# A change to a kernel

A Trainium2 kernel in raw Bass. Each change is traced through the code before it is run; then its result is given, and at the end why.

## The inputs

The reference program's inputs, by name, type and shape:

~~~text
L0_attn_x: float32 [2, 1024, 128]
L0_attn_W_q: float32 [128, 128]
L0_attn_W_k: float32 [128, 128]
L0_attn_W_v: float32 [128, 128]
L0_attn_W_o: float32 [128, 128]
L0_ffn_ln_gamma: float32 [128]
L0_ffn_ln_beta: float32 [128]
L0_ffn_fc1_q: int32 [128, 512]
L0_ffn_fc1_scales: float32 [1, 512]
L0_ffn_fc1_bias: float32 [512]
L0_ffn_fc2_q: int32 [512, 128]
L0_ffn_fc2_scales: float32 [4, 128]
L0_ffn_fc2_bias: float32 [128]
L1_attn_ln_gamma: float32 [128]
L1_attn_ln_beta: float32 [128]
L1_attn_Wq: float32 [128, 128]
L1_attn_bq: float32 [128]
L1_attn_Wk: float32 [128, 128]
L1_attn_bk: float32 [128]
L1_attn_Wv: float32 [128, 128]
L1_attn_bv: float32 [128]
L1_attn_Wo: float32 [128, 128]
L1_attn_bo: float32 [128]
L1_attn_mu: float32 [1, 1, 1, 1]
L1_ffn_w_gate: int32 [384, 128]
L1_ffn_w_up: int32 [384, 128]
L1_ffn_w_down: int32 [128, 384]
L2_attn_norm1_g: float32 [128]
L2_attn_norm1_b: float32 [128]
L2_attn_qkv_w: float32 [384, 128]
L2_attn_proj_w: float32 [128, 128]
L2_attn_proj_b: float32 [128]
L2_attn_norm2_g: float32 [128]
L2_attn_norm2_b: float32 [128]
L2_attn_fc1_w: float32 [512, 128]
L2_attn_fc1_b: float32 [512]
L2_attn_fc2_w: float32 [128, 512]
L2_attn_fc2_b: float32 [128]
L2_ffn_gate_w: float32 [16, 128]
L2_ffn_gate_bias: float32 [16]
L2_ffn_gate_proj: float32 [16, 176, 128]
L2_ffn_up_proj: float32 [16, 176, 128]
L2_ffn_down_proj: float32 [16, 128, 176]
L2_ffn_shared_gate_w: float32 [352, 128]
L2_ffn_shared_up_w: float32 [352, 128]
L2_ffn_shared_down_w: float32 [128, 352]
L3_attn_Wq: float32 [128, 128]
L3_attn_bq: float32 [128]
L3_attn_Wk: float32 [128, 128]
L3_attn_bk: float32 [128]
L3_attn_Wv: float32 [128, 128]
L3_attn_bv: float32 [128]
L3_attn_Wo: float32 [128, 128]
L3_attn_bo: float32 [128]
L3_ffn_Wr: float32 [128, 8]
L3_ffn_br: float32 [8]
L3_ffn_W1: float32 [8, 128, 512]
L3_ffn_b1: float32 [8, 512]
L3_ffn_W2: float32 [8, 512, 128]
L3_ffn_b2: float32 [8, 128]
~~~

## The kernel

This version passes the check below. Parts that the changes do not touch are left out, as marked.

~~~python
import concourse.bass as bass
from concourse import mybir
from contextlib import ExitStack
F32 = mybir.dt.float32
BF16 = mybir.dt.bfloat16
F32R = mybir.dt.float32r
I32 = mybir.dt.int32
ALU = mybir.AluOpType
ACT = mybir.ActivationFunctionType
AX = mybir.AxisListType
P = 128
D = 128
# ... lines 13 to 17 left out
NC = TOK // CH
# ... lines 19 to 24 left out
QH = S // CH
# ... lines 26 to 42 left out
E3, F3 = 8, 512
# ... lines 44 to 51 left out
def sandwich(nc, x, w, cols, rows, rope, fc1q, fc2q, s2row, l1int, l2fc, r2w, r2b, moe2,
             r3b, moe3a, moe3b, consts, out):
    ctx = ExitStack()
    with ctx:
# ... lines 56 to 62 left out
        with nc.sbuf_tensor("SHARED", [P, NARENA + TOK], F32) as shared:
            pass
        ROUNDED = [(a, b, sb(f"ROUNDED{a}", [P, b - a], F32R)) for a, b in zip(PIECES, PIECES[1:])]
# ... lines 66 to 97 left out
        def bank(i, a=0, b=CH):
            return PS[:, i * CH + a:i * CH + b]
# ... lines 100 to 114 left out
        def rounded(at, n):
            a, b, piece = [x for x in ROUNDED if x[0] <= at < x[1]][0]
            assert at + n <= b
            return piece[:, at - a:at - a + n]
# ... lines 119 to 154 left out
        y_ready = sem("y_ready")
# ... lines 156 to 168 left out
        class Edge:
            def __init__(self, name, slot=None, y=None, y_at=(4, 5, 6, 7), t_at=(0, 1, 0, 1), add=None,
                         inner=False, turn=True, eps2=None, keep=False, scale=1.0, bias=None, split=False,
                         pool_apply=()):
                self.name, self.slot, self.y, self.y_at, self.t_at = name, slot, y, y_at, t_at
                self.add, self.inner, self.turn, self.eps2, self.keep = add, inner, turn, eps2, keep
                self.scale, self.bias, self.split, self.pool_apply = scale, bias, split, pool_apply
                self.norm_y = slot is not None
            def stream(self):
                return XH if self.inner else X
            def count(self, c, counted):
                return sum(counted(edges[n]) for n, k in ORDER[:ORDER.index((self.name, c)) + 1])
            def n_y(self, c):
                return self.count(c, lambda e: e.norm_y)
            def n_x(self, c):
                return self.count(c, lambda e: e.turn)
            def n_keep(self, c):
                return self.count(c, lambda e: e.keep)
            def n_scale(self, c):
                return sum(edges[n].turn and k not in edges[n].pool_apply
                           for n, k in ORDER[:ORDER.index((self.name, c)) + 1])
            def y_tile(self, t):
                if self.add is not None:
                    return tile(XH, t)
                return bank(self.y_at[t // TPC], t % TPC * D, t % TPC * D + D)
            def wait_y(self, eng, c):
                eng.wait_ge(self.y, c + 1 if self.inner else self.n_y(c))
# ... lines 196 to 199 left out
        def four(c):
            return slice(c * TPC, c * TPC + TPC)
# ... lines 202 to 208 left out
        def dve_y(dve, own, e, c):
            e.wait_y(dve, c)
            if e.add is not None:
                own.wait()
                own.link(dve.scalar_tensor_tensor(out=chunk(XH, c), in0=bank(e.y_at[c]), scalar=e.add,
                                                  in1=chunk(XH, c), op0=ALU.mult, op1=ALU.add))
            dve_stats(dve, own, STY, MVY[:, e.slot], e.y_tile, c).then_inc(y_var, 1)
        def dve_x(dve, own, e, c):
# ... lines 217 to 223 left out
            elif e.inner:
                e.wait_y(dve, c)
                own.wait()
                own.link(dve.tensor_tensor(chunk(XH, c), chunk(XH, c), bank(e.y_at[c]), ALU.add))
# ... lines 228 to 244 left out
        def dve_edge(dve, own, e, before=lambda c: None):
# ... lines 246 to 259 left out
        def pool_x(own, e, c):
# ... lines 261 to 266 left out
            if c in e.pool_apply:
# ... lines 268 to 285 left out
        def act_apply(act, e, c):
            act.wait_ge(x_scale, e.n_scale(c))
            for t in tiles(c):
                ins = act.activation(tile(XN, t), tile(e.stream(), t), ACT.Identity, scale=RSX[:, t:t + 1],
                                     bias=NBX[:, t:t + 1])
            ins.then_inc(xn_ready, 1)
        def act_turned(act, e, c):
            act.wait_ge(xt_ready, e.n_x(c))
            src = bank(e.t_at[c])
            if e.split:
# ... lines 296 to 302 left out
        def act_edge(act, e):
            for s in range(NC + 1):
                if s < NC:
                    act_apply(act, e, s)
                if 0 <= s - 1 < NC:
                    act_turned(act, e, s - 1)
        def act_rolled(act, e, stage):
            act_apply(act, e, 0)
            for c in range(NC):
                act_turned(act, e, c)
                if c + 1 < NC:
                    act_apply(act, e, c + 1)
                stage(c)
        def pe_turn_x(pe, e, c):
            pe.wait_ge(xn_ready, e.n_x(c))
            for t in tiles(c):
                ins = pe.transpose(bank(e.t_at[c], t % TPC * D, t % TPC * D + D), tile(XN, t), ident[:, :])
# ... lines 320 to 326 left out
        A = {}
        def sems(L, names):
            for nm in names.split():
# ... lines 330 to 349 left out
        def pool_bias_rows(own):
            pool = own.eng
            pool.wait_ge(c_in, 48)
            for n, (src, rest, dst) in enumerate(((RWS, RW1, RW0), (RW1, RWS, RB[:, :]))):
# ... lines 354 to 383 left out
        def pe_qkv0(pe):
# ... lines 385 to 387 left out
            for c in range(NC):
# ... lines 389 to 396 left out
                for m, name in enumerate(("q0", "qs0", "k0", "ks0")):
# ... lines 398 to 404 left out
        def dve_rope(dve, L, i0, i1):
            for i in range(i0, i1):
                c, m = divmod(i, 2)
                pos = slice((c % QH) * CH, (c % QH) * CH + CH)
# ... lines 409 to 490 left out
        def sp_stack_second(sp, L):
            sp.wait_ge(A[L, "part2"], 2 * NC)
            for dst, parts in QK_ROWS:
                m = 0 if dst is qx else 1
                for t, part in enumerate(parts):
# ... lines 496 to 527 left out
        def pe_y(pe, t, pairs, bias, at=4 * CH, ready=None):
# ... lines 529 to 531 left out
            for n, (a, b) in enumerate(pairs):
                ins = pe.matmul(dst, a, b, start=bias is None and n == 0,
                                stop=n == len(pairs) - 1 and (bias is None or t % TPC == TPC - 1))
            if t % TPC == TPC - 1:
                ins.then_inc(ready or y_ready, 1)
        def act_attention_end(act, L, at, chunks=(2, 3)):
# ... lines 538 to 543 left out
        MAXES = [(0, 0), (6, 1), (2, 0), (7, 1), (6, 0), (5, 0), (5, 1), (4, 1), (4, 0), (7, 0), (3, 0), (1, 0)]
# ... lines 545 to 550 left out
        def max_cols(j):
            qt, hi = MAXES[j]
            return (qt + 1) * P - CH if hi else min(CH, (qt + 1) * P)
# ... lines 554 to 567 left out
        def pe_max(pe, slots, m):
            g, u = divmod(m, NMAX)
# ... lines 570 to 573 left out
            j, p = divmod(u, 2)
            qt, hi = MAXES[j]
            n = max_cols(j)
            diag = qt // TPC == hi
# ... lines 578 to 580 left out
            for x in range(2):
                r = slice(64 * x, 64 * x + ROWS)
                ins = pe.matmul(PS[:, slot(k, x):slot(k, x) + n], q[r, p, qt * P:qt * P + P],
                                key[r, p, hi * CH:hi * CH + n], start=True, stop=not diag)
            for half in range(2 if diag else 0):
                at = n - P + half * 64
                for x in range(2):
                    r = slice(64 * x, 64 * x + 64)
# ... lines 589 to 591 left out
        def dve_max(dve, slots, m):
            g, u = divmod(m, NMAX)
            if g >= NG:
                return
            j, p = divmod(u, 2)
            qt, hi = MAXES[j]
            k = slots.take()
            dve.wait_ge(A[0, "a_mm"], k + 1)
            dst = NMH[g % 2][:, 2 * p:2 * p + 2, qt - TPC:qt - TPC + 1] if hi else NM[g % 2][:, 2 * p:2 * p + 2, qt:qt + 1]
# ... lines 601 to 638 left out
        def pe_scores(pe, g, s, p):
# ... lines 640 to 642 left out
            for x in range(2):
                n = HG * (NSTEP * g + s) + 2 * p + x
                at = RING0[n % 3]
                r = slice(64 * x, 64 * x + ROWS + SHIFT0)
# ... lines 647 to 650 left out
                r = slice(64 * x, 64 * x + 64)
# ... lines 652 to 665 left out
        def pe_weighted(pe, t, part):
            g, s = divmod(t, NSTEP)
# ... lines 668 to 685 left out
        def act_out0(act, n):
            g, qh = divmod(n, QH)
# ... lines 688 to 709 left out
        def turn_due(m):
            g, u = divmod(m, NMAX)
# ... lines 712 to 730 left out
        def dve_beside_attend0(dve, own, g, s):
# ... lines 732 to 745 left out
            if g == 7 and s in (9, 10):
                c = s - 9
                dve.wait_ge(xt_ready, e.n_x(c))
                dve.tensor_scalar(chunk(hT, c), bank(e.t_at[c]), e.scale, e.bias, ALU.mult, ALU.add).then_inc(h_ready, 1)
# ... lines 750 to 844 left out
        NTH = {tile: v for v, tile in enumerate(SCORED)}
        GATES = [(n // 2, j) for n, j in SCORED if n % 2]
        SLOT = {tile: w for w, tile in enumerate(GATES)}
        def pe_tile(pe, n, j):
# ... lines 849 to 856 left out
            for f in range(a, b):
                kt, h = divmod(f, HG)
                r = slice(64 * (h % 2), 64 * (h % 2) + rows)
# ... lines 860 to 1067 left out
        MG = arena(3584, R2 * P)
        MU = arena(6784, R2 * P)
        MD = arena(9984, R2 * P)
        WB5 = [arena(13184 + CH * i, CH) for i in range(3)] + [arena(32256, CH)]
        M3A = arena(14784, E3 * F3)
        M3B = arena(18880, E3 * F3)
        WB7 = [arena(14208, CH), arena(32256, CH), arena(22976, CH)]
        SEM7 = (2, 3, 0)
        MGH, MUH = rounded(14784, R2 * P), rounded(14784 + R2 * P, R2 * P)
        MDH = rounded(0, R2 * P)
        MGL, MUL, MDL = [rounded(3584 + R2 * P * i, R2 * P) for i in range(3)]
        M3AH, M3BH = rounded(3584, E3 * F3), rounded(3584 + E3 * F3, E3 * F3)
        M3AL, M3BL = rounded(14784, E3 * F3), rounded(14784 + E3 * F3, E3 * F3)
# ... lines 1081 to 1093 left out
        def sp_late(sp):
# ... lines 1095 to 1103 left out
            for part, e0, e1 in ((3, 0, 2), (4, 2, 4), (5, 4, E3)):
                k = slice(e0 * F3, e1 * F3)
                gm = SHARED5 - (-e1 * F3 // P)
                um = SHARED5 - (-(18880 - 17984 + e1 * F3) // P)
                early.setdefault(min(gm, R2) if part < 5 else R2, []).append(("gm", part, M3A[:, k], moe3a[:, k]))
                early.setdefault(min(um, R2), []).append(("um", part, M3B[:, k], moe3b[:, k]))
# ... lines 1110 to 1143 left out
        def pe_ffn_unit(pe, n, w1, u):
            if u >= 2:
                pe.wait_ge(A[n, "f_act"], u - 1)
            c, m = divmod(u, 4)
            pe.matmul(bank(FB[n][u % 2]), w1[:, m * P:m * P + P], chunk(hT, c), start=True, stop=True)\
              .then_inc(A[n, "f_mm"], 1)
        def pe_ffn_down(pe, n, w2, hid, bias, c):
            pe.wait_ge(A[n, "f_act"], 4 * c + 4)
            for i in range(TPC):
                pe_y(pe, TPC * c + i, [(hid[c % 2][:, m, i * P:i * P + P], w2[:, m * D:m * D + D])
                                       for m in range(4)], bias)
        def act_ffn(act, n, c, hid, func, scale, bias):
            if c >= 2:
                act.wait_ge(y_ready, YB[n] + c - 1)
            for u in range(4 * c, 4 * c + 4):
                act_ffn_unit(act, n, u, hid, func, scale, bias)
        def act_ffn_unit(act, n, u, hid, func, scale, bias):
            c, m = divmod(u, 4)
# ... lines 1162 to 1174 left out
        def pe_glu_gate(pe, n):
            c, m = divmod(n, M3)
# ... lines 1177 to 1181 left out
        def pe_glu_up(pe, n):
            c, m = divmod(n, M3)
# ... lines 1184 to 1197 left out
        def dve_glu(dve, n):
            c, m = divmod(n, M3)
            dve.wait_ge(A[3, "sg"], n + 1)
            dve.wait_ge(A[3, "mm"], n + 1)
            if m == 0 and c >= 2:
                dve.wait_ge(y_ready, YB[3] + c - 1)
# ... lines 1204 to 1458 left out
        def act_first_between(act):
# ... lines 1460 to 1472 left out
            act_apply(act, e1, 2)
            act_turned(act, e1, 2)
            act_apply(act, e1, 3)
            act.wait_ge(y_ready, YB[1] + 1)
# ... lines 1477 to 1481 left out
            act_apply(act, e2, 0)
            act.wait_ge(y_ready, YB[1] + 2)
            silu(12)
            silu(13)
            act_apply(act, e2, 1)
# ... lines 1487 to 1504 left out
            act_apply(act, e2, 2)
# ... lines 1506 to 1510 left out
            act_apply(act, e2, 3)
            act_turned(act, e2, 3)
        def act_between(act):
# ... lines 1514 to 1524 left out
            act_apply(act, e3, 2)
# ... lines 1526 to 1528 left out
            act_apply(act, e3, 3)
# ... lines 1530 to 1532 left out
            act_apply(act, e4, 0)
# ... lines 1534 to 1536 left out
            act_apply(act, e4, 1)
# ... lines 1538 to 1544 left out
            act_apply(act, e4, 2)
            act_apply(act, e4, 3)
# ... lines 1547 to 1556 left out
            act_apply(act, e4b, 0)
            act_turned(act, e4b, 0)
            act_apply(act, e4b, 1)
# ... lines 1560 to 1566 left out
            act_apply(act, e4b, 2)
            gelu(4)
            act_apply(act, e4b, 3)
# ... lines 1570 to 1573 left out
            act.wait_ge(y_ready, YB[4] + 1)
            gelu(8)
            act_apply(act, e5, 0)
# ... lines 1577 to 1580 left out
            act.wait_ge(y_ready, YB[4] + 2)
# ... lines 1582 to 1584 left out
            act_apply(act, e5, 1)
# ... lines 1586 to 1741 left out
        def owners(r):
            k = ORDER5[r]
            cuts = [(e, max(k * P, e * I2), min(k * P + P, e * I2 + I2)) for e in range(E2)]
            return [(e, slice(a - k * P, z - k * P)) for e, a, z in cuts if a < z]
# ... lines 1746 to 1749 left out
        def sp_weights5(sp, c, r):
            n = weighted(R2 * c + r)
            slot = n % len(WB5)
            if n >= len(WB5):
                k, j = divmod(n - len(WB5), R2 - SHARED5)
# ... lines 1755 to 1758 left out
        def weights_landed5(c, r):
            n = weighted(R2 * c + r)
            done = [(k, j) for k in range(NC) for j in range(SHARED5, R2)][0:n + 1]
            return n % len(WB5), 16 * sum(len(owners(j)) for m, (k, j) in enumerate(done) if m % len(WB5) == n % len(WB5))
# ... lines 1763 to 1772 left out
        def dve_route5_a(dve, own, b):
            top1, top2, low, best, gs, gr = G5
            pair = CMP5[0].rearrange("p t g k -> p (t g k)")
            hi, lo = [pair[:, 64 * i:64 * i + 64].rearrange("p (n j) -> p n j", j=2) for i in range(2)]
# ... lines 1777 to 1781 left out
            dve.tensor_tensor(hi, v[:, :, 0:2], v[:, :, 2:4], ALU.max)
            own.link(dve.tensor_tensor(lo, v[:, :, 0:2], v[:, :, 2:4], ALU.min))
            dve.tensor_tensor(flat[0], hi[:, :, 0], hi[:, :, 1], ALU.max)
            dve.tensor_tensor(flat[1], hi[:, :, 0], hi[:, :, 1], ALU.min)
            own.link(dve.tensor_tensor(flat[2], lo[:, :, 0], lo[:, :, 1], ALU.max))
# ... lines 1787 to 1827 left out
        for nm in ("htl", "w", "w_own", "gm", "um", "sg", "t", "p", "hi", "h", "dm", "ot"):
# ... lines 1829 to 1837 left out
        def pool_split_weights(pool, stage, n, raw, hi, rest):
            pool.tensor_copy(hi, raw).then_inc(A[stage, "w_own"], 1)
            pool.wait_ge(A[stage, "w_own"], n + 1)
            pool.tensor_tensor(rest, raw, hi.bitcast(F32), ALU.subtract).then_inc(A[stage, "w"], 1)
# ... lines 1842 to 1846 left out
        W5 = {piece: n for n, piece in enumerate(SPLITS5)}
        def weighted(i):
            c, r = divmod(i, R2)
            return (R2 - SHARED5) * c + max(0, r - SHARED5)
        def pool_split5(pool, m, k):
            raw, hi, rest = dict(g=(MG, MGH, MGL), u=(MU, MUH, MUL), d=(MD, MDH, MDL))[m]
            at = slice(k * RP * P, (k + 1) * RP * P)
            pool_split_weights(pool, 5, W5[m, k], raw[:, at], hi[:, at], rest[:, at])
# ... lines 1855 to 1871 left out
        def pe_turn_y(pe, e, c, src, ready, n):
            pe.wait_ge(ready, n)
            for t in tiles(c):
                ins = pe.transpose(bank(e.y_at[c], t % TPC * D, t % TPC * D + D), tile(src, t), ident[:, :])
            ins.then_inc(y_ready, 1)
# ... lines 1877 to 1881 left out
        def gate5(eng, i):
            c, r = divmod(i, R2)
# ... lines 1884 to 1887 left out
        def pe_moe5(pe):
            def down(i):
                c, r = divmod(i, R2)
                pe.wait_ge(A[5, "hi"], i + 1)
# ... lines 1892 to 1897 left out
                k = slice(ORDER5[r] * D, ORDER5[r] * D + D)
                pe_hidden_parts(pe, bank(5), (MDH[:, k], MDL[:, k]), (HD5[i % LAG5], HL5[i % LAG5]),
                                r == 0, r == R2 - 1, A[5, "h"], i + 1).then_inc(A[5, "dm"], 1)
            def gate(i):
                c, r = divmod(i, R2)
                k = slice(ORDER5[r] * P, ORDER5[r] * P + P)
# ... lines 1904 to 1911 left out
            for i in range(N5):
                c, r = divmod(i, R2)
                x = (chunk(hR, c), chunk(HTL[5], c))
                k = slice(ORDER5[r] * P, ORDER5[r] * P + P)
# ... lines 1916 to 1973 left out
        def act_moe5(act):
            def upper(i):
# ... lines 1976 to 1978 left out
                act.activation(HD5[i % LAG5], up_bank5(i), ACT.Copy).then_inc(A[5, "hi"], 1)
# ... lines 1980 to 1990 left out
            for i in range(N5):
                c, r = divmod(i, R2)
# ... lines 1993 to 2001 left out
        def act_beside_moe5(act, c, r):
            if c == 0 and r == 0:
                act_turn_weights5(act, 0)
            if c == 0 and r == 3:
                act_apply(act, edges[5], 2)
            if c == 0 and r == 4:
                act_apply(act, edges[5], 3)
# ... lines 2009 to 2016 left out
            if c and r == (17 if c == 3 else 9):
                act_apply(act, edges[6], c - 1)
            if c and r == (21 if c == 3 else 12):
                act_turned(act, edges[6], c - 1)
            if c == 3 and r in (5, 6):
                act_apply(act, edges[7], r - 5)
# ... lines 2023 to 2038 left out
        def dve_moe5(dve, own):
            def rest(i):
                dve.wait_ge(A[5, "hi"], i + 1)
                dve.tensor_tensor(HL5[i % LAG5], up_bank5(i), HD5[i % LAG5].bitcast(F32), ALU.subtract)\
                   .then_inc(A[5, "h"], 1)
            for i in range(N5):
                c, r = divmod(i, R2)
# ... lines 2046 to 2055 left out
                c1, r1 = divmod(i + 1, R2)
                if i + 1 < N5 and r1 >= SHARED5 and not gate_on_pool5(c1, r1):
                    gate5(dve, i + 1)
                dve_beside_moe5(dve, own, c, r)
            rest(N5 - 1)
        def dve_beside_moe5(dve, own, c, r):
            if c == 0 and r == 0:
                dve_x(dve, own, edges[5], 2)
            if c == 0 and r == 1:
                dve_x(dve, own, edges[5], 3)
            if c == 0 and r == 12:
                dve_route5_a(dve, own, 1)
            if c == 0 and r == 15:
                dve_route5_b(dve, own, 1)
            if c == 0 and r == 18:
                dve_route5_c(dve, own, 1)
            if c == 0 and r == 21:
                dve_route5_d(dve, own, 1)
            if c and r == (12 if c == 3 else 5):
                dve_y(dve, own, edges[6], c - 1)
            if c and r == (14 if c == 3 else 6):
                dve_x(dve, own, edges[6], c - 1)
            if c in (1, 2) and r == 15:
                dve_lin_features(dve, c - 1, 0)
            if c in (1, 2) and r == 18:
                dve_lin_features(dve, c - 1, 1)
            if c == 2 and r == 20:
                dve_lin_kv(dve, 0)
            if c == 3 and r == 0:
                dve_y(dve, own, edges[7], 0)
            if c == 3 and r == 1:
                dve_y(dve, own, edges[7], 1)
            if c == 3 and r == 2:
                dve_x(dve, own, edges[7], 0)
            if c == 3 and r == 3:
                dve_x(dve, own, edges[7], 1)
            if c == 3 and r == 10:
                dve_logits7(dve, 0)
                dve_logits7(dve, 1)
            if c == 3 and r == 11:
                dve_route7_a(dve, own, 0)
            if c == 3 and r == 13:
                dve_route7_b(dve, own, 0)
            if c == 3 and r == 15:
                dve_route7_b2(dve, own, 0)
            if c == 3 and r == 17:
                dve_route7_c(dve, own, 0)
        def pool_moe5(pool, pw):
            for i in range(N5):
                c, r = divmod(i, R2)
                if gate_on_pool5(c, r):
                    if not gate_on_pool5(c, r - 1) and i > SHARED5:
                        pool.wait_ge(A[5, "t"], weighted(i))
                    gate5(pool, i)
                pool_beside_moe5(pw, c, r)
        def pool_beside_moe5(pw, c, r):
            if c and r == (13 if c == 3 else 6):
                pool_y(pw, edges[6], c - 1)
            if c and r == (15 if c == 3 else 7):
                pool_x(pw, edges[6], c - 1)
            if c == 3 and r in (1, 2):
                pool_y(pw, edges[7], r - 1)
            if c == 3 and r in (3, 4):
                pool_x(pw, edges[7], r - 3)
        def pool_from_moe5(pool, pw):
            pool.wait_ge(late_in[3], 16 * N_LATE[3])
            pool_split7(pool, 0)
            pool_rest_of_h(pool, 7, 0)
            pool_rest_of_h(pool, 7, 1)
            pool_split7(pool, 1)
            pool_y(pw, edges[6], 3)
            pool_x(pw, edges[6], 3)
            pool.wait_ge(late_in[4], 16 * N_LATE[4])
            pool_split7(pool, 2)
            pool_split7(pool, 3)
            pool.wait_ge(late_in[5], 16 * N_LATE[5])
            for e in range(4, E3):
                pool_split7(pool, e)
            for c in range(2, 4):
                pool_y(pw, edges[7], c)
            for c in range(2, 4):
# ... lines 2137 to 2148 stand in the diff
        RING7 = LAG7 + 1
        HM7 = (0, 1, 2, 5)
        GE7 = [spare[:, 512 * i:512 * i + 512] for i in range(4)] + [arena(2560, 512)]
        HG7 = [rounded(512 * i, 512) for i in range(RING7)]
        HL7 = [work_rounded(512 * i, 512) for i in (0, 1, 2, 3, 9)]
        YE7 = [work(2048 + 512 * i, 512) for i in range(2)]
        CA7 = work(3072, 512)
        CB7 = work(3584, 512)
        CC7 = work(4096, 512)
        ACC7 = arena(11776, TOK)
        M7 = E3 * 4
        N7 = M7 * NC
        def grid7(i, e):
            at = S + D + i * KT * E3
            return QSF[:, at:at + KT * e].rearrange("p (t e) -> p t e", e=e)
        SC7, SEL7, U7, V7, W7_, BEST7, MX7 = [grid7(i, E3) for i in range(6)] + [grid7(6, 2)]
        def pe_logits7(pe, c):
            pe.wait_ge(h_ready, edges[7].n_x(c))
            for t in tiles(c):
                at = t % TPC * E3
                ins = pe.matmul(bank(6 + c % QH, at, at + E3), tile(XH, t), R3W, start=True, stop=True)
            ins.then_inc(A[7, "lg"], 1)
        def dve_logits7(dve, c):
            dve.wait_ge(A[7, "lg"], c + 1)
            k = slice(c % QH * TPC, c % QH * TPC + TPC)
            dve.tensor_tensor(SC7[:, k], bank(6 + c % QH, 0, TPC * E3).rearrange("p (t e) -> p t e", e=E3),
                              R3B.unsqueeze(1).broadcast_to([P, TPC, E3]), ALU.add).then_inc(A[7, "lgs"], 1)
        def dve_route7_a(dve, own, b):
            dve.wait_ge(A[7, "lgs"], QH * b + QH)
            own.link(dve.tensor_reduce(out=MX7[:, :, 0:1], in_=SC7, axis=AX.X, op=ALU.max))
            dve.tensor_tensor(SC7, SC7, MX7[:, :, 0:1].broadcast_to([P, KT, E3]), ALU.subtract)\
               .then_inc(A[7, "sc"], 1)
        def dve_route7_b(dve, own, b):
            dve.wait_ge(A[7, "sc2"], 2 * b + 1)
            own.link(dve.tensor_reduce(out=MX7[:, :, 0:1], in_=SC7, axis=AX.X, op=ALU.add))
            own.link(dve.reciprocal(MX7[:, :, 1:2], MX7[:, :, 0:1]))
            own.link(dve.tensor_tensor(SC7, SC7, MX7[:, :, 1:2].broadcast_to([P, KT, E3]), ALU.mult))
            dve_top_k(dve, own, SC7, E3, 2, SEL7, BEST7, (U7, V7, W7_), KT)
        def dve_route7_b2(dve, own, b):
            dve_top_k_ties(dve, own, SC7, E3, 2, SEL7, BEST7, (U7, V7, W7_), KT)
            dve.tensor_tensor(SC7, SC7, BEST7[:, :, 0:1].broadcast_to([P, KT, E3]), ALU.subtract)\
               .then_inc(A[7, "sc"], 1)
        def dve_route7_c(dve, own, b):
            dve.wait_ge(A[7, "sc2"], 2 * b + 2)
            own.link(dve.tensor_tensor(SEL7, SEL7, SC7, ALU.mult))
            own.link(dve.tensor_reduce(out=MX7[:, :, 0:1], in_=SEL7, axis=AX.X, op=ALU.add))
            own.link(dve.reciprocal(MX7[:, :, 1:2], MX7[:, :, 0:1]))
            for h in range(QH):
                k = slice(h * TPC, h * TPC + TPC)
                ins = dve.tensor_tensor(CW7[b][:, :, h], SEL7[:, k], MX7[:, k, 1:2].broadcast_to([P, TPC, E3]), ALU.mult)
            ins.then_inc(A[7, "cw"], 1)
        def act_route7(act, b, i):
            flat = SC7.rearrange("p t e -> p (t e)")
            act.wait_ge(A[7, "sc"], 2 * b + i + 1)
            act.activation(flat, flat, ACT.Exp).then_inc(A[7, "sc2"], 1)
        def pe_turn_weights7(pe, b):
            pe.wait_ge(A[7, "cw"], b + 1)
            for k in range(TPC):
                ins = pe.transpose(bank(6, k * P, k * P + P)[0:QH * E3], CW7[b][:, k].rearrange("p h e -> p (h e)"),
                                   ident[:, :])
            ins.then_inc(A[7, "cwT"], 1)
        def act_turn_weights7(act, b):
            act.wait_ge(A[7, "cwT"], b + 1)
            if b:
                act.wait_ge(A[5, "wx"], 16 * (B + b))
            act.activation(WT7, bank(6)[0:QH * E3], ACT.Copy).then_inc(A[7, "cwTs"], 1)
        def sp_weights_out7(sp, b):
            sp.wait_ge(A[7, "cwTs"], b + 1)
            sp.dma_start(wx7[QH * E3 * b:QH * E3 * (b + 1)], WT7).then_inc(A[5, "wx"], 16)
            sp.wait_ge(A[5, "wx"], 16 * (B + b + 1))
        def sp_weights7(sp, n):
            slot = n % len(WB7)
            if n >= len(WB7):
                sp.wait_ge(A[7, "cc"], n - len(WB7) + 1)
            sp.dma_start(WB7[slot], wx7[n:n + 1].broadcast_to([P, CH])).then_inc(w5_in[SEM7[slot]], 16)
        def weights_landed7(n):
            slot = n % len(WB7)
            stage5 = [len(owners(j)) for k in range(NC) for j in range(SHARED5, R2)][SEM7[slot]::len(WB5)]
            return w5_in[SEM7[slot]], 16 * (sum(stage5) + n // len(WB7) + 1)
        def summed(n):
            c, e = divmod(n, E3)
            return (E3 - 1) * c + e
        def pe_moe7(pe):
            pe.wait_ge(A[7, "cwTs"], 1)
            pe_turn_y(pe, edges[6], 3, OT5, A[5, "ot"], NC)
# ... lines 2234 to 2255 stand in the diff
                    pe_parts(pe, bank(HM7[i % len(HM7)]), (M3AH[:, at], M3AL[:, at]), (chunk(hR, c), chunk(HTL[7], c)),
                             True, True).then_inc(A[7, "hm"], 1)
                if LAG7 <= i < N7 + LAG7:
                    second(i - LAG7)
                pe_beside_moe7(pe, c, m)
            pe_turn_y(pe, edges["end"], 3, ACC7, A[7, "acc"], summed(E3 * NC - 1))
        def pe_beside_moe7(pe, c, m):
            if c == 0 and m == 4:
                pe_lin_features(pe, 2, 0)
            if c == 0 and m == 9:
                pe_lin_features(pe, 2, 1)
            if c == 0 and m == 11:
                pe.wait_ge(A[6, "vf"], 5)
                pe_turn_x(pe, edges[6], 3)
            if c == 0 and m == 14:
                pe_lin_features(pe, 3, 0)
            if c == 0 and m == 18:
                pe_lin_features(pe, 3, 1)
            if c == 0 and m == 23:
                pe_lin_kv(pe, 1)
            if c == 0 and m == 26:
# ... lines 2277 to 2290 stand in the diff
                pe_turn_y(pe, edges["end"], 0, ACC7, A[7, "acc"], summed(E3 - 1))
            if c == 2 and m == 18:
                pe_turn_y(pe, edges["end"], 1, ACC7, A[7, "acc"], summed(2 * E3 - 1))
            if c == 3 and m == 14:
                pe.wait_ge(x_sum, edges["end"].n_y(0))
                pe_turn_y(pe, edges["end"], 2, ACC7, A[7, "acc"], summed(3 * E3 - 1))
        def act_moe7(act):
            for i in range(N7 + 5):
                c, m = divmod(i, M7)
# ... lines 2300 to 2308 stand in the diff
                        act.wait_ge(A[7, "w2"], n - RING7 + 1)
                    act.activation(HG7[n % RING7], GE7[n % RING7], ACT.Copy).then_inc(A[7, "hi"], 1)
                if i % 4 == 0 and 8 <= i:
                    n = (i - 8) // 4
                    act.wait_ge(A[7, "w2"], 4 * n + 4)
                    if n >= 2:
                        act.wait_ge(A[7, "cb"], n - 1)
                    act.activation(YE7[n % 2], bank(3 + n % 2), ACT.Identity, bias=col("eb2", n % E3))\
                       .then_inc(A[7, "ye"], 1)
                act_beside_moe7(act, c, m)
        def act_beside_moe7(act, c, m):
            if c == 0 and m == 5:
                act_lin_features(act, 2, 0)
            if c == 0 and m == 10:
                act_lin_features(act, 2, 1)
            if c == 0 and m == 12:
                act_turned(act, edges[6], 3)
            if c == 0 and m == 15:
                act_lin_features(act, 3, 0)
            if c == 0 and m == 19:
# ... lines 2329 to 2343 stand in the diff
            dve_x(dve, own, edges[6], 3)
            def station(n, k):
                c, e = divmod(n, E3)
                if k == 0:
                    dve.wait_ge(A[7, "ye"], n + 1)
                    if n:
                        dve.wait_ge(A[7, "cb"], n)
                    dve.tensor_scalar(CA7, YE7[n % 2], 0.0, None, ALU.max).then_inc(A[7, "ca"], 1)
                elif k == 1:
                    dve.wait_ge(A[7, "ca"], n + 1)
                    if n:
                        dve.wait_ge(A[7, "cc"], n)
                    dve.scalar_tensor_tensor(out=CB7, in0=YE7[n % 2], scalar=0.0, in1=CA7,
                                             op0=ALU.min, op1=ALU.add).then_inc(A[7, "cb"], 1)
                elif k == 2:
                    dve.wait_ge(A[7, "cb"], n + 1)
                    dve.wait_ge(*weights_landed7(n))
                    if n >= 2:
                        dve.wait_ge(A[7, "acc"], summed(n - 1))
                    dst = chunk(ACC7, c) if e == 0 else CC7
                    dve.tensor_tensor(dst, CB7, WB7[n % len(WB7)], ALU.mult).then_inc(A[7, "cc"], 1)
                elif e:
                    dve.wait_ge(A[7, "cc"], n + 1)
# ... lines 2367 to 2374 stand in the diff
                    dve.tensor_tensor(HL7[k], GE7[k], HG7[k].bitcast(F32), ALU.subtract).then_inc(A[7, "lo"], 1)
                if 9 <= i:
                    station((i - 9) // 4, (i - 9) % 4)
                dve_beside_moe7(dve, own, c, m)
            dve_end(dve, own, 3)
        def dve_end(dve, own, c):
            dve_y(dve, own, edges["end"], c)
            dve_x(dve, own, edges["end"], c)
            dve_shift(dve, own, c)
        def dve_beside_moe7(dve, own, c, m):
            if c == 0 and m == 7:
                dve_lin_features(dve, 2, 0)
            if c == 0 and m == 11:
                dve_lin_features(dve, 2, 1)
            if c == 0 and m == 16:
                dve_lin_features(dve, 3, 0)
            if c == 0 and m == 20:
                dve_lin_features(dve, 3, 1)
            if c == 0 and m == 24:
                dve_lin_kv(dve, 1)
            if c == 1 and m == 1:
                dve_y(dve, own, edges[7], 2)
                dve_y(dve, own, edges[7], 3)
            if c == 1 and m == 3:
# ... lines 2399 to 2414 stand in the diff
            if c == 2 and m == 18:
                dve_x(dve, own, edges["end"], 0)
                dve_shift(dve, own, 0)
            if c == 2 and m == 20:
                dve_y(dve, own, edges["end"], 1)
            if c == 2 and m == 22:
                dve_x(dve, own, edges["end"], 1)
                dve_shift(dve, own, 1)
            if c == 3 and m == 16:
                dve_y(dve, own, edges["end"], 2)
            if c == 3 and m == 18:
                dve_x(dve, own, edges["end"], 2)
                dve_shift(dve, own, 2)
        edges = {0: Edge(0, t_at=(0, 1, 2, 3)),
                 1: Edge(1, 0, y_ready, y_at=(1, 3, 6, 7), t_at=(1, 3, 0, 2), pool_apply=(0, 1), eps2=1, keep=True, scale=col("g0"), bias=col("b0")),
                 2: Edge(2, 1, y_ready, t_at=(0, 2, 0, 2), add=0.5, eps2=2, scale=col("g1"), bias=col("bb1")),
                 3: Edge(3, 2, y_ready, y_at=(7, 7, 6, 7), t_at=(7, 7, 0, 1), pool_apply=(0, 1)),
                 4: Edge(4, 3, y_ready, eps2=1, keep=True, scale=col("g2a"), bias=col("b2a")),
# ... lines 2433 to 2439 stand in the diff
        NBASE = 3
        block = ctx.enter_context(nc.Block())
        def dve_first_between(dve, own):
            e1, e2 = edges[1], edges[2]
            dve_y(dve, own, e1, 2)
            dve_x(dve, own, e1, 2)
            dve_y(dve, own, e1, 3)
            dve_x(dve, own, e1, 3)
            dve_keep(dve, own, e1, 2)
            dve_y(dve, own, e2, 0)
            dve_y(dve, own, e2, 1)
            dve_x(dve, own, e2, 0)
            dve_x(dve, own, e2, 1)
            dve_y(dve, own, e2, 2)
            dve_keep(dve, own, e1, 3)
            dve_x(dve, own, e2, 2)
            rest_of_part0(dve, 1, 0, (0,))
            rest_of_part0(dve, 1, 0, (1,))
            part2(dve, 1, 0, (0,))
            rest_of_part0(dve, 1, 1, (0,))
            part2(dve, 1, 0, (1,))
            rest_of_part0(dve, 1, 1, (1,))
            part2(dve, 1, 1, (0,))
            part2(dve, 1, 1, (1,))
            dve_y(dve, own, e2, 3)
            dve_x(dve, own, e2, 3)
        def dve_between(dve, own):
            e3, e4, e4b, e5 = edges[3], edges[4], edges["4b"], edges[5]
            last = QH * NG - 1
            dve.wait_ge(A[1, "mul"], NTILE * QH * NG)
            dve_glu(dve, 0)
            dve_out1_copy(dve, last)
            dve_glu(dve, 1)
            dve_out1_norm(dve, last)
            dve_glu(dve, 2)
            dve_y(dve, own, e3, 2)
            dve_glu(dve, 3)
            dve_x(dve, own, e3, 2)
            dve_y(dve, own, e3, 3)
            dve_glu(dve, 4)
            dve_y(dve, own, e4, 0)
            dve_glu(dve, 5)
            dve_x(dve, own, e3, 3)
            dve_glu(dve, 6)
            dve_x(dve, own, e4, 0)
            dve_glu(dve, 7)
            dve_y(dve, own, e4, 1)
            dve_glu(dve, 8)
            dve_glu(dve, 9)
            dve_x(dve, own, e4, 1)
            dve_glu(dve, 10)
            dve_y(dve, own, e4, 2)
            dve_glu(dve, 11)
            dve_keep(dve, own, e4, 0)
            dve_x(dve, own, e4, 2)
            dve_y(dve, own, e4, 3)
            dve.memset(VF[:, :, D:D + 1], 1.0)
            dve_feature(dve, own, 0, 0)
            dve_feature(dve, own, 0, 1)
            dve_feature(dve, own, 0, 2)
            dve_feature(dve, own, 1, 0)
            dve_feature(dve, own, 1, 1)
            dve_feature(dve, own, 1, 2)
            dve_x(dve, own, e4, 3)
            late(dve, 1)
            dve_kv_blocks(dve, 0)
            dve_linear_norm(dve, own, 0)
            dve_linear_norm(dve, own, 1)
            dve_linear_norm(dve, own, 2)
            dve_linear_norm(dve, own, 3)
            dve_keep(dve, own, e4, 1)
            dve_feature(dve, own, 2, 0)
            dve_feature(dve, own, 2, 1)
            dve_x(dve, own, e4b, 0)
            dve_feature(dve, own, 2, 2)
            dve_feature(dve, own, 3, 0)
            dve_feature(dve, own, 3, 1)
            dve_feature(dve, own, 3, 2)
            dve_x(dve, own, e4b, 1)
            dve_kv_blocks(dve, 1)
# ... lines 2520 to 2561 left out
        def pool_between(pool, pw):
# ... lines 2563 to 2605 left out
            for piece in SPLITS5[11:]:
                pool_split5(pool, *piece)
        @block.sync
        def _(sp):
            xv = x.rearrange("b (k p) d -> p (b k) d", p=P)
            Xv = X[:, :].rearrange("p (t d) -> p t d", d=D)
            for c in range(NC):
                k = slice(c * TPC, c * TPC + TPC)
# ... lines 2614 to 2626 left out
            for c in range(NC):
                k = slice(c * TPC, c * TPC + TPC)
# ... lines 2629 to 2723 left out
def layout(inputs):
# ... lines 2725 to 2765 left out
    s2row = np.broadcast_to(f["L0_ffn_fc2_scales"].reshape(1, -1), (P, F3))
# ... lines 2767 to 2779 left out
    moe3b = tiles(f["L3_ffn_W2"].reshape(E3 * F3, D))
# ... lines 2781 to 2785 left out
def kernel(**inputs):
# ... lines 2787 to 2800 left out
    for i, (shape, dtype) in enumerate(_OUTS):
# ... lines 2802 to 2806 left out
~~~

## The check

Each version is built for the chip and then run in the instruction-level simulator with its race detector on. The run must end, and the outputs must be finite and agree with the reference within bounds. A version can fail by a data race, a semaphore race, a deadlock, NaN or inf, wrong values, a read of memory that it has not written, or a refusal by the build. The simulator fills memory that was never written with NaN and refuses most reads of bytes that still belong to an earlier tile.

## Change 1, to the kernel above

~~~diff
--- before.py
+++ after.py
@@ -2137,12 +2137,29 @@
                 pool_x(pw, edges[7], c)
             for c in range(2, 4):
                 pool_rest_of_h(pool, 7, c)
+            for e in RAW7:
+                pool.wait_ge(A[7, "w2"], M7 + 4 * e + 4)
+                pool_split7_down(pool, e)
             for c in range(NC):
                 pool_y(pw, edges["end"], c)
+        RAW7 = (1, 2, 4, 5)
+        SPLITS7 = [(n, e) for e in range(E3) for n in range(2) if n == 0 or e not in RAW7] + [(1, e) for e in RAW7]
+        W7 = {piece: i for i, piece in enumerate(SPLITS7)}
+        def raw7(i):
+            c, m = divmod(i, M7)
+            return c < QH and m // 4 in RAW7 or i >= N7 - 4
+        def hidden_split7(i):
+            return sum(not raw7(j) for j in range(i + 1))
+        def pool_split7_up(pool, e):
+            k = slice(e * F3, e * F3 + F3)
+            pool_split_weights(pool, 7, W7[0, e], M3A[:, k], M3AH[:, k], M3AL[:, k])
+        def pool_split7_down(pool, e):
+            k = slice(e * F3, e * F3 + F3)
+            pool_split_weights(pool, 7, W7[1, e], M3B[:, k], M3BH[:, k], M3BL[:, k])
         def pool_split7(pool, e):
-            k = slice(e * F3, e * F3 + F3)
-            pool_split_weights(pool, 7, 2 * e, M3A[:, k], M3AH[:, k], M3AL[:, k])
-            pool_split_weights(pool, 7, 2 * e + 1, M3B[:, k], M3BH[:, k], M3BL[:, k])
+            pool_split7_up(pool, e)
+            if e not in RAW7:
+                pool_split7_down(pool, e)
         for nm in ("hm", "ge", "hi", "lo", "w2", "ye", "ca", "cb", "cc", "acc", "lgs"):
             A[7, nm] = sem(f"S7_{nm}")
         LAG7 = 4
@@ -2234,22 +2251,27 @@
             def second(i):
                 n, k = divmod(i, 4)
                 m = i % M7
-                pe.wait_ge(A[7, "hi"], i + 1)
-                if k == 0:
-                    if n >= 2:
-                        pe.wait_ge(A[7, "ye"], n - 1)
-                    if n < E3:
-                        pe.wait_ge(A[7, "w"], 2 * n + 2)
+                e = n % E3
+                if k == 0 and n >= 2:
+                    pe.wait_ge(A[7, "ye"], n - 1)
                 at = slice(m * D, m * D + D)
+                if raw7(i):
+                    pe.wait_ge(A[7, "ge"], i + 1)
+                    pe.matmul(bank(3 + n % 2), M3B[:, at], GE7[i % RING7], start=k == 0, stop=k == 3)\
+                      .then_inc(A[7, "w2"], 1)
+                    return
+                pe.wait_ge(A[7, "hi"], hidden_split7(i))
+                if k == 0 and n // E3 == (QH if e in RAW7 else 0):
+                    pe.wait_ge(A[7, "w"], W7[1, e] + 1)
                 pe_hidden_parts(pe, bank(3 + n % 2), (M3BH[:, at], M3BL[:, at]), (HG7[i % RING7], HL7[i % RING7]),
-                                k == 0, k == 3, A[7, "lo"], i + 1).then_inc(A[7, "w2"], 1)
+                                k == 0, k == 3, A[7, "lo"], hidden_split7(i)).then_inc(A[7, "w2"], 1)
             for i in range(N7 + LAG7):
                 c, m = divmod(i, M7)
                 if i < N7:
                     if m == 0:
                         pe.wait_ge(A[7, "htl"], c + 1)
                     if c == 0 and m % 4 == 0:
-                        pe.wait_ge(A[7, "w"], m // 2 + 1)
+                        pe.wait_ge(A[7, "w"], W7[0, m // 4] + 1)
                     if i >= len(HM7):
                         pe.wait_ge(A[7, "ge"], i - len(HM7) + 1)
                     at = slice(m * P, m * P + P)
@@ -2277,14 +2299,14 @@
                 pe_lin_out(pe, 1)
             if c == 0 and m == 31:
                 pe_lin_proj(pe, 1)
-            if c == 1 and m == 11:
+            if c == 1 and m == 12:
                 pe_turn_x(pe, edges[7], 2)
-            if c == 1 and m == 12:
+            if c == 1 and m == 14:
                 pe_turn_x(pe, edges[7], 3)
-            if c == 1 and m == 16:
+            if c == 1 and m == 18:
                 pe_logits7(pe, 2)
                 pe_logits7(pe, 3)
-            if c == 1 and m == 30:
+            if c == 1 and m == 31:
                 pe_turn_weights7(pe, 1)
             if c == 2 and m == 14:
                 pe.wait_ge(A[7, "cwTs"], 2)
@@ -2300,9 +2322,12 @@
                 if i < N7:
                     act.wait_ge(A[7, "hm"], i + 1)
                     if i >= RING7:
-                        act.wait_ge(A[7, "lo"], i - RING7 + 1)
+                        if raw7(i - RING7):
+                            act.wait_ge(A[7, "w2"], i - RING7 + 1)
+                        else:
+                            act.wait_ge(A[7, "lo"], hidden_split7(i - RING7))
                     act.activation(GE7[i % RING7], bank(HM7[i % len(HM7)]), ACT.Gelu, bias=col("eb1", m)).then_inc(A[7, "ge"], 1)
-                if 1 <= i < N7 + 1:
+                if 1 <= i < N7 + 1 and not raw7(i - 1):
                     n = i - 1
                     act.wait_ge(A[7, "ge"], n + 1)
                     if n >= RING7:
@@ -2329,15 +2354,17 @@
                 act_lin_features(act, 3, 1)
             if c == 0 and m == 27:
                 act_lin_out(act, 1)
-            if c == 1 and m == 12:
+            if c == 1 and m in (9, 11):
+                act_apply(act, edges[7], 2 if m == 9 else 3)
+            if c == 1 and m == 13:
                 act_turned(act, edges[7], 2)
-            if c == 1 and m == 13:
+            if c == 1 and m == 15:
                 act_turned(act, edges[7], 3)
-            if c == 1 and m == 19:
+            if c == 1 and m == 21:
                 act_route7(act, 1, 0)
-            if c == 1 and m == 25:
+            if c == 1 and m == 26:
                 act_route7(act, 1, 1)
-            if c == 1 and m == 31:
+            if c == 2 and m == 0:
                 act_turn_weights7(act, 1)
         def dve_moe7(dve, own):
             dve_y(dve, own, edges[6], 3)
@@ -2367,8 +2394,8 @@
                     dve.tensor_tensor(chunk(ACC7, c), chunk(ACC7, c), CC7, ALU.add).then_inc(A[7, "acc"], 1)
             for i in range(N7 + 9):
                 c, m = divmod(i, M7)
-                if i < N7:
-                    dve.wait_ge(A[7, "hi"], i + 1)
+                if i < N7 and not raw7(i):
+                    dve.wait_ge(A[7, "hi"], hidden_split7(i))
                     if i >= RING7:
                         dve.wait_ge(A[7, "w2"], i - RING7 + 1)
                     k = i % RING7
@@ -2399,16 +2426,16 @@
                 dve_x(dve, own, edges[7], 2)
             if c == 1 and m == 5:
                 dve_x(dve, own, edges[7], 3)
-            if c == 1 and m == 17:
+            if c == 1 and m == 19:
                 dve_logits7(dve, 2)
                 dve_logits7(dve, 3)
-            if c == 1 and m == 18:
+            if c == 1 and m == 20:
                 dve_route7_a(dve, own, 1)
-            if c == 1 and m == 21:
+            if c == 1 and m == 23:
                 dve_route7_b(dve, own, 1)
-            if c == 1 and m == 23:
+            if c == 1 and m == 25:
                 dve_route7_b2(dve, own, 1)
-            if c == 1 and m == 27:
+            if c == 1 and m == 28:
                 dve_route7_c(dve, own, 1)
             if c == 2 and m == 16:
                 dve_y(dve, own, edges["end"], 0)
@@ -2433,7 +2460,7 @@
                  "4b": Edge("4b", None, A[4, "pj"], inner=True, scale=col("g2b"), bias=col("b2b")),
                  5: Edge(5, 4, y_ready, t_at=(0, 1, 6, 7), add=1.0, split=True),
                  6: Edge(6, 5, y_ready, y_at=(6, 6, 6, 6), t_at=(7, 7, 7, 7), pool_apply=(3,)),
-                 7: Edge(7, 6, y_ready, y_at=(6, 7, 6, 7), t_at=(6, 7, 6, 7), split=True, pool_apply=(2, 3)),
+                 7: Edge(7, 6, y_ready, y_at=(6, 7, 6, 7), t_at=(6, 7, 6, 7), split=True),
                  "end": Edge("end", 7, y_ready, y_at=(6, 7, 6, 7), turn=False)}
         def turned(n):
             return edges[n].n_x(NC - 1)
~~~

### Trace

1. Hunks in order.
- Pool: new `RAW7` loop of late down splits, placed before `pool_y(pw, edges["end"], c)`; new `SPLITS7`, `W7`, `raw7`, `hidden_split7`; `pool_split7` divided into up (M3A) and down (M3B).
- PE `second`: raw branch on `M3B` and `GE7` into banks 3 and 4; the `hi`, `lo` and `w` thresholds change, as does the gate's `w` threshold.
- PE beside: turns at m 12 and 14, logits 18, weight turn 31.
- ACT: reuse wait for `GE7` by `w2` or `lo`; `hi` skipped for raw units.
- ACT beside: `act_apply` of edge 7 at m 9 and 11; turned 13 and 15; route 21 and 26; weight turn at c 2, m 0.
- DVE: `lo` skipped for raw units; logits and routing moved later.
- Edge 7: `pool_apply=(2, 3)` removed.

2. Numbers. `M7` = 32, `N7` = 128, and `QH` = 2 with four chunks in all. `raw7(i)` holds for experts 1, 2, 4, 5 in chunks 0 and 1, and for i = 124..127, which is chunk 3, m = 28..31, expert 7. `SPLITS7` gives (0,0)=0, (1,0)=1, (0,1)=2, (0,2)=3, (0,3)=4, (1,3)=5, (0,4)=6, (0,5)=7, (0,6)=8, (1,6)=9, (0,7)=10, (1,7)=11, then (1,1)=12 to (1,5)=15. Pool calls run 0, 1, 2, 3, then `range(4, E3)`, then the `RAW7` loop, the same order. `w_own` and `w` therefore meet n + 1 each time.

3. Who orders PE's raw read of `M3B` behind its DMA? The gate for expert 1 waits `W7[0, 1] + 1` = 3, an increment Pool makes after `pool.wait_ge(late_in[3], 16 * N_LATE[3])`. Experts 2 and 4 follow the waits on `late_in[4]` and `late_in[5]`. The `early` entries put the "gm" and "um" pieces under one part number, so the raw reads are ordered.

4. Does the late split overwrite operands still in use? For e = 1 Pool waits `w2` >= 32 + 4 + 4 = 40, which is completion of unit 39, the last chunk-1 unit of expert 1. In chunk 2, n = 17 waits `w` >= 13 before the split operands. For e = 5 Pool waits 56, and PE needs 16 at n = 21. Pool reaches the loop only after `pool_rest_of_h(pool, 7, c)` for chunks 2 and 3, so `htl` is not held back by it. No cycle here.

5. Ring of five. ACT at i = 9 reuses slot 4: `raw7(4)` is true, so it waits `w2` >= 5; `second(4)` is issued by PE at iteration 8, before gate 9. At i = 5 it waits `lo` >= `hidden_split7(0)` = 1. In the middle, unit 57 is split: ACT emits `hi` for it at i = 58, and DVE and PE use the same `hidden_split7(57)`. At the end, i = 127 looks at unit 122, a split one. `HG7` and `HL7` are still rewritten behind `w2`, whose count includes raw units. Counts agree on all three engines.

6. Can the shifted routing lock? DVE's `sc` at i = 52 needs no `hi`, as unit 52 is raw. ACT consumes it at i = 53. DVE's `b2` at i = 57 needs `hi` of 57, which ACT emits at i = 58 ahead of its beside call, where it waits for the second `sc`. Route c sits at i = 60, after ACT's i = 58; `hi` of 60 comes at ACT i = 61. PE's weight turn at 63 follows, and ACT's at 64. All waits point backwards. SP's order in this phase is left out.

7. `act_apply` of edge 7, chunks 2 and 3, on ACT: does it overwrite `XN` under a PE transpose? Edge 6 chunk 3 was turned at c 0, m 11 and `act_turned` waited on `xt_ready` at m 12, before ACT reaches c 1, m 9. The threshold `n_scale` now counts these two chunks. `pool_x` has a branch on `c in e.pool_apply`; its other body is left out. DVE supplies `dve_x` at m 3 and 5, earlier than m 9 and 11.

8. Banks 6 and 7. Turns at 12 and 14, evacuated at 13 and 15; logits wait on `h_ready`; DVE's read at 19 precedes `cw`, for which the turn at 31 waits. Banks 3 and 4 keep `ye` >= n - 1 in both branches. Each expert's four units are wholly raw or wholly split, so `start=k == 0` opens each group, in line with the first-matmul rule in the Trainium skill's PSUM page. The raw operands `M3B` and `GE7` are both F32 in SBUF and the output is one 512-column bank, which is legal.

9. What does `M3B` hold when units 124..127 read it? `M3B = arena(18880, E3 * F3)`, while `M3BL` is `rounded(14784 + E3 * F3, E3 * F3)` = `rounded(18880, 4096)`. `SHARED` is opened and released with `pass`, and the `ROUNDED` pieces are laid after it, so both names appear to cover the same offsets; the body of `arena` is left out. The stage-5 pair `MG = arena(3584, ...)` and `MGL` at `rounded(3584, ...)` has the same form, and the new late splits for `RAW7` make sense only if a split destroys the raw words.

10. Expert 7 is not in `RAW7`, so `pool_split7(pool, 7)` calls `pool_split7_down` early. `pool.tensor_tensor(rest, raw, hi.bitcast(F32), ALU.subtract)` writes raw minus hi over `M3B[:, 3584:4096]`. PE waited for it at n = 7 with `w` >= 12. Nothing reloads the raw weights in the printed lines.

11. Follow unit 124: n = 31, k = 0, m = 28, `at` = 3584..3712. PE waits `ge` >= 125 and runs `pe.matmul(bank(3 + n % 2), M3B[:, at], GE7[i % RING7], ...)`. The stationary operand is the small rounding remainder, and the high part in `M3BH` is never multiplied. Units 125..127 do likewise. Bank 4 holds almost zero, `YE7` becomes almost the bias alone, and `ACC7` chunk 3 loses expert 7's product for every token routed there. The reads are ordered and the bytes were written, so no race or NaN arises; the numbers are finite and wrong.

12. Weighing. Semaphore counts, ring reuse and the moved applies close. The defect on every schedule is the raw tail over an already split expert 7. With top 2 of 8, roughly a quarter of the last chunk's tokens would be affected, far beyond rounding. The forecast is wrong values; the remaining doubt lies in the omitted body of `arena` and in the width of the bounds.

Verdict before the run: it gives wrong values (chance of passing: 8 in 100).

### Result

The version read memory that it had not written, or went out of bounds.

~~~text
RuntimeError: Attempt to read data for sbuf tensor SHARED (id: 9) accessed memory that's potentially conflicting with
  - ROUNDED14784 (line 57, 
~~~

## Trying a fix

Steps 9 to 11 found this fault: `SHARED` is the raw `M3B` read, and `ROUNDED14784` holds `M3BL`, which expert 7's early split wrote there. The message is cut after "(line 57,". Dropping the tail clause makes units 124..127 use the split operands; `RAW7` stays.

~~~diff
--- before.py
+++ after.py
@@ -2148,5 +2148,5 @@
         def raw7(i):
             c, m = divmod(i, M7)
-            return c < QH and m // 4 in RAW7 or i >= N7 - 4
+            return c < QH and m // 4 in RAW7
         def hidden_split7(i):
             return sum(not raw7(j) for j in range(i + 1))
~~~

Units 124..127 now take `M3BH` and `M3BL`, so no raw read follows its own expert's split. ACT, DVE and PE all derive their counts from `raw7`, so `hi` and `lo` each gain four increments at the end and their thresholds agree. Experts 1, 2, 4 and 5 are still split only after `w2` reaches 40, 44, 52 and 56. A second fault in left-out lines, such as `pool_x` or SP's order, remains possible. Chance of passing: 85 in 100.

The patched version passed the check.

The pass confirms that the clause `or i >= N7 - 4` set off the refusal. The patch cures the fault and gives up only the raw path for units 124..127. The moved turns, routing and `act_apply` calls passed only together. `M3BL` lies in `ROUNDED14784`: `rounded` asserts that each view fits one piece, and the views `M3AL` (14784 to 18880), `MUH` (17984 to 21184, with `R2 * P` = 3200 taken from the starts of `MG` and `MU`) and `M3BL` (18880 to 22976) chain into the piece that starts at 14784. That `M3B` is a view of `SHARED` at the same offsets rests on the left-out body of `arena`, and the message agrees with it. The patched version was not run on a chip.

## Why change 1 failed

The check's own statement covers the case: it refuses most reads of bytes that still belong to an earlier tile, and here it did so although a semaphore orders the read behind the write. Before the change PE took every down product from `M3BH` and `M3BL`, and only Pool's split read raw `M3B`. On hardware those words hold raw minus hi, so expert 7's product in chunk 3 would be nearly lost (not run).

The trace in hindsight. Steps 9 to 11 found the right lines and the right order, but step 11 closed on the wrong outcome: "The reads are ordered and the bytes were written, so no race or NaN arises; the numbers are finite and wrong." It took being written as enough for the simulator to allow the read. Step 9 had already set the two names side by side: an `arena` view and a `ROUNDED` piece laid over the same offsets. The last writer's tensor therefore differs from the reader's, and the refusal comes at the read, before any output can be compared. Step 12 expected wrong values and never weighed this earlier stop.

The recounts in steps 2, 4, 5 and 6 hold: `w_own` order, `w2` >= 40 and 56, `w` >= 13 and 16, and the ring waits. So does `w` >= 12 in step 10.

To carry over. When a change makes a late use read raw weights whose split remainder is stored over them under another tensor's name, check for each such use whether the split has already run. If it has, expect this simulator to refuse the read before the wrong product can reach the output.
